# A change to a kernel

A Trainium2 kernel in raw Bass for eight cores. Each change is traced through the code before it is run; then its result is given, and at the end why.

## The inputs

From the reference program:

~~~python
kernel_name = 'mk_seq_postln_d1_jaxref_2048_4ccf0b'
~~~

The reference program's inputs, by name, type and shape, before any split over the cores:

~~~text
L0_attn_hidden_states: float32 [1, 8192, 2048]
L0_attn_wq: float32 [2048, 2048]
L0_attn_bq: float32 [2048]
L0_attn_wk: float32 [2048, 2048]
L0_attn_bk: float32 [2048]
L0_attn_wv: float32 [2048, 2048]
L0_attn_bv: float32 [2048]
L0_attn_wo: float32 [2048, 2048]
L0_attn_bo: float32 [2048]
L0_ffn_w_up: float32 [4096, 2048]
L0_ffn_w_down: float32 [2048, 4096]
~~~

## The kernel

This version passes the check below. Parts that the changes do not touch are left out, as marked.

~~~python
import math
import contextlib
import numpy as np
import concourse.bass as bass
import concourse.mybir as mybir
from concourse.ap import AP
from concourse.bass_utils import run_bass_kernel_spmd
F32 = mybir.dt.float32
BF16 = mybir.dt.bfloat16
F16 = mybir.dt.float16
F8 = mybir.dt.float8e4
AX = mybir.AluOpType
ACT = mybir.ActivationFunctionType
AXL = mybir.AxisListType
S, D, DF = 8192, 2048, 4096
NH, NCORES = 16, 8
T, NT = 1024, 8
NQ = 104
NWIN, QW, KW = 13, 8, 80
GW = NWIN * 128
NCH, NFCH = 16, 32
# ... lines 22 to 26 left out
RND = 12582912.0
# ... lines 28 to 30 left out
NXR = 64
XRW = 1792
NREST = 4 * XRW
OWN0 = 7 * 128
NPAIR = 64
class Sig:
    def __init__(self, sem, name, marks):
        self.sem, self.name, self.n = sem, name, 0
        self.marks, self.seen = marks, {}
    def up(self, inst, key=None, by=1):
        inst.then_inc(self.sem, by)
        self.n += by
        if key is not None:
            self.seen[key] = self.n
        return inst
    def dma(self, inst, key=None):
        return self.up(inst, key, 16)
# ... lines 48 to 64 left out
def _stage(inputs):
# ... lines 66 to 94 left out
    for c in range(NCORES):
# ... lines 96 to 105 left out
        for h in range(NH):
            for i in range(QW):
                for j in range(10 * i, 10 * i + 10):
                    mask[h * QW + i, 0, j] = ISQD
                    slot = (NWIN - 1) * QW + i
                    if slot < nq and q0 + (NWIN - 1) * KW + j < S:
# ... lines 112 to 115 left out
        m["xt_own"] = np.ascontiguousarray(
            own.reshape(NT, 128, NCH, 128).transpose(0, 3, 2, 1)
            .reshape(NT, 128, D))
        m["xr"] = np.ascontiguousarray(
            xr.reshape(4, XRW, NCH, 128).transpose(2, 0, 3, 1)
            .reshape(NXR, 128, XRW))
# ... lines 122 to 137 left out
def build_program(marks):
# ... lines 139 to 144 left out
    xto_d = din("xt_own", [NT, 128, D])
    xr_d = din("xr", [NXR, 128, XRW])
# ... lines 147 to 153 left out
    wup_d = din("wup", [NFCH, 128, D])
    wdn_d = din("wdn", [NFCH, 128, D])
# ... lines 156 to 158 left out
    bo_d = din("bo", [1, D])
# ... lines 160 to 166 left out
    with contextlib.ExitStack() as stk:
        ent = stk.enter_context
        def sig(name):
            s = Sig(ent(nc.semaphore(name)), name, marks)
            sigs.append(s)
            return s
        mem = ent(nc.sbuf_tensor("mem", [128, 53184], F32))
        pb = [ent(nc.psum_tensor(f"pb{i}", [128, 512], F32)) for i in range(8)]
        def at(off, cols, dt=F32):
            n = cols * {F32: 4, BF16: 2, F16: 2, F8: 1}[dt] // 4
            v = mem.ap()[:, off // 4: off // 4 + n]
            return v if dt == F32 else v.bitcast(dt)
        R1, R2, R3, R4, R5, R6 = (106496, 131072, 159744, 186368, 193024,
                                  199680)
        gsb = at(0, NCH * GW)
        wsl = [at(R1 + 8192 * i, D) for i in range(3)]
        raw = [at(R2 + 8192 * i, D) for i in range(3)]
        xpart = at(R6 + 5952, NXR)
        wpart = at(R6 + 6208, NWIN * NCH)
        xqt = at(R3, NCH * NQ)
        qsb = at(R3 + 6656, D)
        bqb = at(R3 + 14848, D)
        gsl = [at(8192 * i, D) for i in range(13)]
        rsl = [at(R3 + 8192 * i, D) for i in range(3)]
        xwt = [at(155648 + 5120 * i, NCH * KW) for i in range(6)] + \
            [at(R1 + 16384, NCH * KW)]
# ... lines 193 to 199 stand in the diff
        abc = at(R5, GW)
        mask = at(R6, 2 * (KW + 1))
        sm = at(R6 + 704, NWIN * (KW + 1))
        diag = at(R4, GW)
        onesb = at(R6 + 4928, 128, BF16)
        hh4 = at(R6 + 5952, 2048, BF16)
        ident = at(R6 + 10048, 128)
        ones = at(R6 + 10560, 128)
        ident16 = at(R6 + 11072, 128, F16)
        bkt = at(R6 + 11328, NH)
        bvt = at(R6 + 11392, NH)
        stats = at(R6 + 11456, 400)
# ... lines 212 to 217 left out
        smax, ssum, sem_, sdinv, sa = (stat(NWIN) for _ in range(5))
        csv = stat(NH)
        xs1, xs2 = stat(NH), stat(NH)
        wtot, wscale, winv, wtmp = (stat(2) for _ in range(4))
        zsq, zvar, zsd, zr, zu, zmx, hk = (stat(NT) for _ in range(7))
        tmp = stat(16)
        ytmp = stat(16)
        ysa, yqa, ysb, yqb = (stat(NT) for _ in range(4))
        o2s = stat(NT)
        negr = stat(1)
        xh = [at((0 if t < 4 else 65536) + t % 4 * 8192, D, BF16)
              for t in range(NT)]
# ... lines 230 to 236 stand in the diff
        q16 = at(114688, D, F16)
        cb = at(118784, 1024)
        sqd = at(186368, D, BF16)
        bh = at(122880, D, BF16)
        bl = at(126976, D, BF16)
        fmh = at(176128, D, BF16)
        fml = at(180224, D, BF16)
        udump = at(190464, D, BF16)
        ddump = at(40960, D, BF16)
        hq = [at(8192 * t, DF, BF16) for t in range(NT)]
        G = [at(65536 + 16384 * i, DF) for i in range(4)]
        upr = [at(155648 + 4096 * i, 2 * D, F8) for i in range(3)]
# ... lines 249 to 251 left out
        rp = [at(184320 + 2048 * i, 512) for i in range(2)]
        HL = 5
        hh = [at(188416 + 2048 * i, 512, BF16) for i in range(HL)]
        hl = [at(188416 + 2048 * i + 1024, 512, BF16) for i in range(HL)]
        dn = [at(65536 + 16384 * i, 8 * D, F8) for i in range(2)]
        yo = [184320, 192512, 155648, 98304, 106496, 114688, 122880, 163840]
        y = [at(o, D) for o in yo]
        mb = at(172032, D)
        ydump = at(180224, D, BF16)
        d_c, d_q, d_bo, d_hh = sig("d_c"), sig("d_q"), sig("d_bo"), sig("d_hh")
        d_bq = sig("d_bq")
        d_wg = [sig(f"d_wg{i}") for i in range(13)]
# ... lines 264 to 276 stand in the diff
        v_y, a_y, p_y = sig("v_y"), sig("a_y"), sig("p_y")
        def bcast_rows(src, n):
            return AP(src.tensor, src.offset, [[0, n], [1, D]])
        slot_sets = {
            "q": [(gsl[i], d_wg[i]) for i in range(13)],
            "k": [(wsl[i], d_ww[i]) for i in range(3)] +
                 [(rsl[i], d_wr[i]) for i in range(3)],
            "v": [(rsl[1], d_wr[1]), (rsl[2], d_wr[2]), (wsl[2], d_ww[2]),
                  (rsl[0], d_wr[0]), (wsl[1], d_ww[1]), (wsl[0], d_ww[0])],
            "o": [(gsl[i], d_wg[i]) for i in range(4, 8)] +
                 [(wsl[i], d_ww[i]) for i in (1, 0, 2)],
        }
# ... lines 289 to 300 left out
        for t in range(2, NT):
            ring("f", t, 4)
            ring("q", t - 2, 2)
        ring("q", NT - 2, 2)
        ring("q", NT - 1, 2)
# ... lines 306 to 323 left out
            if q < 1 or q > 3:
                return []
            a, b = 2 * (q - 1), 2 * (q - 1) + 1
            out = [(a, k) for k in range(9) if k // 2 == s - 2]
            out += [(b, k) for k in range(9) if k == s - 6]
            return out
        def flips_at(m):
            q, s = m // 16, m % 16
            if 1 <= q <= 3 and s in (7, 8):
                return [(2 * (q - 1), 2 * (s - 7) + k) for k in range(2)]
            if 1 <= q <= 3 and s == 15:
                return [(2 * (q - 1) + 1, k) for k in range(2)]
# ... lines 336 to 368 stand in the diff
            [(2, t) for t in range(8)] + [(3, t) for t in range(8)]
        def sync_prog(sp):
            def weight(i):
                src = (wq_d, wk_d, wv_d, wo_d)[i // 16]
                dst, sem = wslot(i)
                sem.dma(sp.dma_start(
                    out=dst[:, :],
                    in_=src[i % 16 * 128:i % 16 * 128 + 128, :]), i)
            d_q.dma(sp.dma_start(out=xqt[:, :], in_=xq_d), "all")
            for i in range(4):
                weight(i)
            d_c.dma(sp.dma_start(out=ident[:, :], in_=ident_d), "id")
            d_c.dma(sp.dma_start(out=bkt[:, :], in_=bk_d))
            d_c.dma(sp.dma_start(out=bvt[:, :], in_=bv_d))
            d_c.dma(sp.dma_start(out=mask[:, :], in_=mask_d), "all")
            for i in range(4, 10):
                weight(i)
            d_bq.dma(sp.dma_start(out=bqb[0:1, :], in_=bq_d), "all")
            for i in range(10, 13):
                weight(i)
            for i in range(13, 16):
                sp.wait_ge(p_at.sem, p_at["w", i - 13])
# ... lines 391 to 393 left out
            sp.wait_ge(p_at.sem, p_at["qt", 3])
            for i in range(19, 22):
                weight(i)
            for i in range(22, 32):
                sp.wait_ge(p_at.sem, p_at["w", i - 6])
                weight(i)
            def keys(w):
                if w >= 7:
                    sp.wait_ge(p_at.sem, p_at["xt", w - 7, 3])
                    sp.wait_ge(v_x.sem, v_x["wr", w - 7])
                else:
                    sp.wait_ge(p_at.sem,
                               p_at["w", (26, 27, 27, 30, 31, 31, 31)[w]])
                k = xtslot(w)
                d_xt[k].dma(sp.dma_start(out=xwt[k][:, :], in_=xwt_d[w]), w)
            for w in range(NWIN):
                keys(w)
            for i, w in ((32, 7), (33, 9), (34, 10), (35, 12)):
                sp.wait_ge(p_at.sem, p_at["xt", w, 3])
                sp.wait_ge(v_x.sem, v_x["wr", w])
                weight(i)
            for i, w in ((36, 11), (37, 12)):
                sp.wait_ge(p_at.sem, p_at["g", w, 3])
                weight(i)
# ... lines 418 to 428 stand in the diff
            sp.wait_ge(v_at.sem, v_at["band"])
            d_bp.dma(sp.dma_start(out=band_park, in_=band[0:NQ, :]), "all")
            for m in range(16):
                sp.wait_ge(a_w.sem, a_w["sgn", 0, 2 * m + 1])
                d_pk[m % 3].dma(sp.dma_start(out=wup_park[m],
                                             in_=uprb[m % 3][:, :]), m)
            for m in range(16, NPAIR):
                sp.wait_ge(p_f.sem, p_f["up", m - 3])
                if m < 19:
                    sp.wait_ge(d_pk[(m - 3) % 3].sem, d_pk[(m - 3) % 3][m - 3])
                sp.wait_ge(d_pk[m % 16 % 3].sem, d_pk[m % 16 % 3][m % 16])
                d_up[m % 3].dma(sp.dma_start(out=uprb[m % 3][:, :],
                                             in_=wup_park[m % 16]), m)
            def own(t):
                d_yi[t].dma(sp.dma_start(
                    out=y[t][:, :], in_=x_own[t * 128:(t + 1) * 128, :]), t)
            sp.wait_ge(p_f.sem, p_f["up", NPAIR - 1])
# ... lines 446 to 457 left out
            sp.wait_ge(d_bp.sem, d_bp["all"])
            d_m.dma(sp.dma_start(out=mb[:, :],
                                 in_=bcast_rows(band_park[NQ - 1:NQ, :], 128)),
                    "all")
            sp.wait_ge(v_y.sem, v_y["m", 6])
            d_m7.dma(sp.dma_start(out=mb[0:NQ, :], in_=band_park))
            d_m7.dma(sp.dma_start(
                out=mb[NQ:128, :],
                in_=bcast_rows(band_park[NQ - 1:NQ, :], 128 - NQ)), "all")
            for t in range(NT):
                sp.wait_ge(v_y.sem, v_y["y", t])
                d_yo.dma(sp.dma_start(out=y_out[t * 128:(t + 1) * 128, :],
                                      in_=y[t][:, :]), t)
            sp.wait_ge(d_yo.sem, d_yo[NT - 1])
        def gpsimd_prog(gp):
            last = {}
            for s in range(NLOAD):
                k = place(s)
                if k in last:
                    sg, key = raw_free(last[k])
# ... lines 478 to 502 stand in the diff
            seen_by = {}
            def claim(b):
                if b in seen_by:
                    s, key = seen_by[b]
                    te.wait_ge(s.sem, s[key])
            te.wait_ge(d_q.sem, d_q["all"])
            for cc in range(NCH):
                wt, sem = wslot(cc)
                te.wait_ge(sem.sem, sem[cc])
                for ns in range(4):
                    mm = te.matmul(
                        pb[ns][0:NQ, :], xqt[:, cc * NQ:(cc + 1) * NQ],
                        wt[:, ns * 512:(ns + 1) * 512],
                        start=(cc == 0), stop=False)
                if cc == NCH - 1:
                    te.wait_ge(v_at.sem, v_at["consts"])
                    te.wait_ge(d_bq.sem, d_bq["all"])
# ... lines 520 to 525 left out
            te.wait_ge(d_c.sem, d_c["all"])
# ... lines 527 to 671 left out
            te.wait_ge(d_bo.sem, d_bo["all"])
            for ns in range(4):
                claim(4 + ns)
                te.matmul(pb[4 + ns][0:NQ, :], ones[0:1, 0:NQ],
                          bob[0:1, ns * 512:(ns + 1) * 512],
# ... lines 677 to 691 left out
            p = p_z
# ... lines 693 to 707 left out
            def meanrow():
                te.wait_ge(a_z.sem, a_z["bf"])
                te.wait_ge(v_z.sem, v_z["bf"])
                for g in range(4):
                    b = bank("m", 0, g)
                    for j in range(4):
                        for ts in range(2):
                            c0 = (4 * g + j) * 128 + NQ
                            mm = te.matmul(
                                pb[b][0:128 - NQ, :],
                                (bh if ts == 0 else bl)[:, c0:c0 + 128 - NQ],
# ... lines 719 to 722 left out
            def hadx(t, g):
                b = bank("f", t, g)
                if g == 0:
                    te.wait_ge(v_z.sem, v_z["xl", t])
                for j in range(4):
                    c0 = (4 * g + j) * 128
                    for src in (xh[t], xl[t]) + ((bh, bl) if t == 7 else ()):
                        mm = te.matmul(
                            pb[b][:, :], src[:, c0:c0 + 128],
                            hh4[:, j * 512:(j + 1) * 512],
                            start=(j == 0 and src is xh[t]),
                            stop=(t == 7 and j == 3 and src is bl))
# ... lines 735 to 766 left out
            te.wait_ge(d_hh.sem, d_hh["all"])
# ... lines 768 to 771 left out
            for t in range(NT):
# ... lines 773 to 776 left out
            flipq(NT - 2)
            wsum(0, 0)
            flipq(NT - 1)
            p = p_f
            def up_proj(m):
# ... lines 782 to 785 left out
                if m < 16:
                    te.wait_ge(a_w.sem, a_w["sgn", 0, 2 * m + 1])
                else:
                    te.wait_ge(d_up[m % 3].sem, d_up[m % 3][m])
                for c in range(2):
                    for cc in range(NCH):
                        c0 = c * D + cc * 128
                        mm = te.matmul(
                            pb[b][:, c * 256:(c + 1) * 256],
                            upr[m % 3][:, c0:c0 + 128],
# ... lines 796 to 799 left out
            def had2(t, g):
# ... lines 801 to 804 left out
                for j in range(4):
                    n, c0 = n0 + j // 2, j % 2 * 256 + t % 2 * 128
                    for ts in range(2):
                        src = (hh if ts == 0 else hl)[n % HL]
                        mm = te.matmul(
                            pb[b][:, :], src[:, c0:c0 + 128],
# ... lines 811 to 835 left out
            for n, (q, t) in enumerate(downs):
# ... lines 837 to 846 left out
                for fc in range(NFCH):
                    if fc % 4 == 0 and t == 0:
                        i = 8 * q + fc // 4
                        te.wait_ge(a_w.sem, a_w["sgn", 1, i])
                    c0 = fc * 512
                    mm = te.matmul(
                        pb[b][:, :], hq[t][:, fc * 128:(fc + 1) * 128],
                        dn[q % 2][:, c0:c0 + 512],
                        start=(fc == 0), stop=(fc == NFCH - 1))
                p_y.up(mm, ("dn", q, t))
                seen_by[b] = (v_y, ("e", q, t))
        def vector_prog(ve):
            v_at.up(ve.memset(ones[:, :], 1.0))
            v_at.up(ve.memset(sm[:, :], 0.0))
            v_at.up(ve.memset(onesb[0:1, :], 1.0))
# ... lines 862 to 871 stand in the diff
                ve.wait_ge(d_xt[k].sem, d_xt[k][w])
                v_x.up(ve.tensor_reduce(
                    wpart[:, w * NCH:(w + 1) * NCH],
                    apx(xwt[k], 0, [[KW, NCH], [1, KW]]), AXL.X,
                    AX.add), ("wr", w))
            add_tiles(0, 17)
            v = v_at
            ve.wait_ge(p_at.sem, p_at["w", 15])
            for ns in range(2):
                c = slice(ns * 512, (ns + 1) * 512)
                v.up(ve.tensor_copy(qsb[0:NQ, c], pb[ns][0:NQ, :]), ("q", ns))
            ve.wait_ge(d_c.sem, d_c["all"])
            v.up(ve.tensor_copy(ident16[:, :], ident[:, :]))
            for k in range(4):
                ve.wait_ge(p_at.sem, p_at["qt", k])
                v.up(ve.tensor_copy(qtt[:, k * 4 * NQ:(k + 1) * 4 * NQ],
                                    pb[4 + k][:, 0:4 * NQ]), ("qt", k))
            for k in range(4):
                ve.wait_ge(p_at.sem, p_at["beta", k])
# ... lines 891 to 895 left out
            def softmax(bi, tiles):
                w0, nb = SBATCH[bi]
                n1 = KW + 1
                full = apx(sm, w0 * n1, [[n1, nb], [1, n1]])
                body = apx(sm, w0 * n1, [[n1, nb], [1, KW]])
                em = apx(sm, w0 * n1 + KW, [[n1, nb]])
                cut = [s[:, w0:w0 + nb] for s in (smax, ssum, sem_, sdinv, sa)]
                ve.wait_ge(v.sem, v.n)
                ve.wait_ge(p_at.sem, p_at["s", w0 + nb - 1])
                n0 = nb - (1 if bi == NB - 1 else 0)
                v.up(ve.tensor_tensor(
                    apx(sm, w0 * n1, [[n1, n0], [1, KW]]),
                    apx(pb[bi % 2].ap(), 0, [[KW, n0], [1, KW]]),
                    apx(mask, 0, [[0, n0], [1, KW]]), AX.mult),
                    ("s", bi) if bi < NB - 1 else None)
                if bi == NB - 1:
                    v.up(ve.tensor_tensor(
                        sm[:, (NWIN - 1) * n1:(NWIN - 1) * n1 + KW],
                        pb[bi % 2][:, (nb - 1) * KW:nb * KW],
                        mask[:, n1:n1 + KW], AX.mult), ("s", bi))
                ve.wait_ge(v.sem, v.n)
                v.up(ve.tensor_reduce(cut[0], full, AXL.X, AX.max))
                ve.wait_ge(v.sem, v.n)
                v.up(ve.tensor_tensor(full, full, apx(smax, w0, [[1, nb], [0, n1]]),
                                      AX.subtract),
                     ("d", bi))
                add_tiles(*tiles)
                ve.wait_ge(a_at.sem, a_at["e", bi])
                v.up(ve.tensor_reduce(cut[1], full, AXL.X, AX.add))
                v.up(ve.tensor_copy(cut[2], em))
                ve.wait_ge(v.sem, v.n)
                v.up(ve.scalar_tensor_tensor(cut[1], cut[2], float(S - n1),
                                             cut[1], AX.mult, AX.add))
                ve.wait_ge(v.sem, v.n)
                v.up(ve.reciprocal(cut[3], cut[1]))
                v.up(ve.tensor_tensor(
                    body, body, apx(sem_, w0, [[1, nb], [0, KW]]),
                    AX.subtract))
                ve.wait_ge(v.sem, v.n)
                v.up(ve.tensor_tensor(cut[4], cut[2], cut[3], AX.mult))
                v.up(ve.tensor_tensor(
# ... lines 937 to 968 stand in the diff
                ve.wait_ge(v.sem, v.n)
                v.up(ve.tensor_tensor(xs1[:, c], xs1[:, c], xs2[:, c],
                                      AX.add))
                ve.wait_ge(v.sem, v.n)
                v.up(ve.tensor_scalar(
                    apx(gsb, 4 * g * GW + (NWIN - 1) * 128 + QW - 1,
                        [[GW, 4], [QW, NH]]),
                    apx(xs1, 4 * g, [[1, 4], [0, NH]]), 1.0 / S, None,
                    AX.mult), ("cs", g))
            ve.wait_ge(v_x.sem, v_x["wr", NWIN - 1])
            v.up(ve.tensor_reduce(
                xs2[:, :], apx(wpart, 0, [[1, NCH], [NCH, NWIN]]), AXL.X,
                AX.add))
            ve.wait_ge(a_at.sem, a_at["g", NWIN - 1, 3])
            colsum(0)
            v.up(ve.tensor_tensor(
                apx(diag, 0, [[128, NWIN], [1, 128]]),
                apx(ident, 0, [[0, NWIN], [1, 128]]),
# ... lines 987 to 993 stand in the diff
                           0.0))
            ve.wait_ge(p_at.sem, p_at["w", 47])
            for b in range(4):
                v.up(ve.tensor_copy(csv[:, 4 * b:4 * b + 4],
                                    apx(pb[b].ap(), NQ - 1, [[NQ, 4]])))
            ve.wait_ge(v.sem, v.n)
            for h in range(NH):
                v.up(ve.scalar_tensor_tensor(
                    apx(ctxt, h * NQ, [[QW, NWIN], [1, QW]]),
                    apx(abc, h * QW, [[128, NWIN], [1, QW]]),
                    csv[:, h:h + 1],
                    apx(pb[h // 4].ap(), h % 4 * NQ, [[QW, NWIN], [1, QW]]),
                    AX.mult, AX.add), ("cx", h) if h < NH - 1 else "cx")
            def low(t):
# ... lines 1008 to 1016 stand in the diff
                c = slice(ns * 512, (ns + 1) * 512)
                v.up(ve.tensor_copy(band[0:NQ, c], pb[4 + ns][0:NQ, :]),
                     "band")
            def recip(v, dst, src, scr):
                ve.wait_ge(v.sem, v.n)
                v.up(ve.reciprocal(dst, src))
                ve.wait_ge(v.sem, v.n)
                v.up(ve.tensor_tensor(scr, src, dst, AX.mult))
                ve.wait_ge(v.sem, v.n)
                v.up(ve.tensor_scalar(scr, scr, -1.0, 2.0, AX.mult, AX.add))
                ve.wait_ge(v.sem, v.n)
                v.up(ve.tensor_tensor(dst, dst, scr, AX.mult))
                ve.wait_ge(v.sem, v.n)
            def wsum(m):
                ve.wait_ge(a_w.sem, a_w["abs", m, 31])
                v_w.up(ve.tensor_reduce(wtot[:, m:m + 1],
                                        wabs[:, 32 * m:32 * m + 32],
                                        AXL.X, AX.add), ("sum", m))
            def wscl(m, b):
                c = slice(m, m + 1)
                ve.wait_ge(p_w.sem, p_w[m])
                v_w.up(ve.tensor_scalar(wscale[:, c], pb[b][:, 0:1], WMEAN,
                                        EPS, AX.mult, AX.max), ("tot", m))
                recip(v_w, winv[:, c], wscale[:, c], wtmp[:, c])
            def wround(m, j):
                s = sgn_slot(m, j)
                k = place(s)
                ve.wait_ge(d_r[k].sem, d_r[k][s])
# ... lines 1045 to 1051 stand in the diff
                c0 = 4 * k * 128
                ve.wait_ge(a_z.sem, a_z["bh", k])
                v.up(ve.scalar_tensor_tensor(
                    apx(bl, c0, [[128, 4], [1, NQ]]),
                    apx(pb[zb["b", 0, k]].ap(), 0, [[NQ, 4], [1, NQ]]), 1.0,
                    apx(bh, c0, [[128, 4], [1, NQ]]),
                    AX.bypass, AX.subtract), ("bl", k))
            ve.wait_ge(v.sem, v.n)
            v.up(ve.tensor_copy(apx(bl, NQ, [[128, NCH], [1, 128 - NQ]]),
                                apx(bl, NQ - 1, [[128, NCH], [0, 128 - NQ]])),
                 "bf")
            for g in range(4):
                c = slice(g * 512, (g + 1) * 512)
                ve.wait_ge(a_z.sem, a_z["mh", g])
# ... lines 1066 to 1073 stand in the diff
                if g == 1:
                    ve.wait_ge(v.sem, v.n)
                one = cb[:, g // 2 * 512:g // 2 * 512 + 512]
                two = pb[zb["f", t, g]][:, :]
                o = (g - 1) * 512
                v.up(ve.tensor_tensor(fc_[:, o:o + 512], one, two, AX.add))
                v.up(ve.tensor_tensor(fc_[:, o + 512:o + 1024], one, two,
                                      AX.subtract), ("bf", t, g))
            def bsum(t):
                ve.wait_ge(v.sem, v.n)
                v.up(ve.tensor_tensor(fb[:, 0:1024], fc_[:, 0:1024],
                                      fc_[:, 1024:2048], AX.add))
                v.up(ve.tensor_tensor(fb[:, 1024:2048], fc_[:, 0:1024],
# ... lines 1087 to 1089 left out
            def peak(t):
                c = slice(t, t + 1)
                ve.wait_ge(v.sem, v.n)
                v.up(ve.tensor_reduce(zmx[:, c], fb[:, :], AXL.X, AX.max,
# ... lines 1094 to 1097 left out
            def quant(t):
# ... lines 1099 to 1108 left out
                if t >= 1:
                    ve.wait_ge(p_z.sem, p_z["xq", t - 1, 1])
# ... lines 1111 to 1115 left out
            for t in range(NT):
                peak(t)
                if t < NT - 1:
# ... lines 1119 to 1126 left out
                if t < NT - 1:
# ... lines 1128 to 1179 left out
            def piece(t, k):
# ... lines 1181 to 1190 left out
                elif k == 1:
                    v_f.up(ve.tensor_tensor(odd, even, odd, AX.subtract))
                elif k == 2:
# ... lines 1194 to 1197 left out
                elif k == 3:
# ... lines 1199 to 1202 left out
                elif k == 4:
                    v_f.up(ve.tensor_reduce(tmp[:, 8:9], TT[:, :], AXL.X,
                                            AX.max, apply_absolute_value=True))
                elif k == 5:
                    v_f.up(ve.tensor_reduce(tmp[:, 9:11], even, AXL.X, AX.max,
                                            apply_absolute_value=True))
                elif k == 6:
                    v_f.up(ve.tensor_reduce(tmp[:, 11:12], tmp[:, 8:11],
                                            AXL.X, AX.max))
                    ve.wait_ge(v_f.sem, v_f.n)
                    v_f.up(ve.tensor_scalar(tmp[:, 12:13], tmp[:, 11:12],
                                            hk[:, c], EPS, AX.mult, AX.max))
                    recip(v_f, tmp[:, 13:14], tmp[:, 12:13], tmp[:, 14:15])
                    v_f.up(ve.tensor_scalar(tmp[:, 15:16], tmp[:, 13:14],
                                            hk[:, c], 127.0, AX.mult,
                                            AX.mult))
                    v_f.up(ve.tensor_scalar(o2s[:, c], tmp[:, 12:13],
# ... lines 1220 to 1225 stand in the diff
                        apx(hq16, 0, [[2048, 2], [1, 1024]]), even,
                        tmp[:, 15:16], RND16, AX.mult, AX.add), ("fin", t))
                else:
                    v_f.up(ve.tensor_scalar(
                        apx(hq16, 1024, [[2048, 2], [1, 1024]]), tt,
                        tmp[:, 15:16], RND16, AX.mult, AX.add), ("q", t))
            v = v_z
            for m in range(NSTEP):
                if m < 14:
                    wround(0, 2 * m + 4)
                    wround(0, 2 * m + 5)
                if m >= 1 and blocks_at(m - 1) and blocks_at(m - 1)[1] >= 4:
# ... lines 1238 to 1304 left out
            for t in range(NT):
# ... lines 1306 to 1310 left out
                if t < 7:
                    ve.wait_ge(d_m.sem, d_m["all"])
# ... lines 1313 to 1315 left out
            ve.wait_ge(d_m7.sem, d_m7["all"])
# ... lines 1317 to 1346 left out
            for t in range(NT):
                if t + 1 < NT:
                    evict(25 + t)
                norm(t)
        def scalar_prog(se):
            a = a_at
            se.wait_ge(p_at.sem, p_at["w", 15])
            for ns in range(2, 4):
                c = slice(ns * 512, (ns + 1) * 512)
                a.up(se.activation(qsb[0:NQ, c], pb[ns][0:NQ, :], ACT.Copy),
                     ("q", ns))
            for h in range(NH):
                for k in range(4):
                    b = (4 + h * 4 + k) % 8
                    se.wait_ge(p_at.sem, p_at["gq", h, k] if k < 3
                               else p_at["w", 16 + h])
                    a.up(se.activation(
# ... lines 1364 to 1366 left out
                        ACT.Copy), ("gq", h, k))
# ... lines 1368 to 1372 left out
            def probs(bi):
# ... lines 1374 to 1376 left out
                se.wait_ge(p_at.sem, p_at["ET", bi])
                a.up(se.activation(ets[0:KW, w0 * 128:(w0 + nb) * 128],
                                   pb[2 + bi % 2][0:KW, 0:nb * 128],
                                   ACT.Copy), ("ET", bi))
            def turn(w):
                for k in range(4):
                    se.wait_ge(p_at.sem, p_at["xt", w, k])
                    a.up(se.activation(
                        xws[w % 2][0:KW, k * 512:(k + 1) * 512],
                        pb[4 + k][0:KW, :], ACT.Copy), ("xt", w, k))
            def mix(w):
                for k in range(4):
                    se.wait_ge(p_at.sem, p_at["g", w, k])
                    a.up(se.activation(
# ... lines 1391 to 1398 stand in the diff
                probs(bi)
                for w in range(w0, w0 + nb):
                    if 2 <= w + 1 < NWIN:
                        turn(w + 1)
# ... lines 1403 to 1408 stand in the diff
                n = 512 if i < 3 else 128
                se.wait_ge(p_at.sem, p_at["a", i])
                a.up(se.activation(abc[:, i * 512:i * 512 + n],
                                   pb[4 + i][:, 0:n], ACT.Copy,
                                   scale=float(S)), ("a", i))
            def wabsum(m, k):
                s = abs_slot(m, k)
# ... lines 1416 to 1428 stand in the diff
                k = place(sgn_slot(m, j))
                se.wait_ge(v_w.sem, v_w["rnd", m, j])
                if m == 0:
                    c0, dst = j % 2 * D, upr[j // 2 % 3]
                    if j // 2 >= 3 and j % 2 == 0:
                        o = j // 2 - 3
                        se.wait_ge(d_pk[o % 3].sem, d_pk[o % 3][o])
                        se.wait_ge(p_f.sem, p_f["up", o])
                else:
# ... lines 1438 to 1444 stand in the diff
            wabsum(0, 0)
            wabsum(0, 1)
            for h in range(NH):
                se.wait_ge(v_at.sem, v_at["cx", h] if h < NH - 1
                           else v_at["cx"])
# ... lines 1450 to 1467 stand in the diff
                    apx(bh, 4 * k * 128, [[128, 4], [1, NQ]]),
                    apx(pb[zb["b", 0, k]].ap(), 0, [[NQ, 4], [1, NQ]]),
                    ACT.Copy), ("bh", k))
            se.wait_ge(a.sem, a.n)
# ... lines 1472 to 1486 stand in the diff
                    se.wait_ge(v_z.sem, v_z["bf", t - 1, 3])
                a.up(se.activation(cb[:, g * 256:g * 256 + 512],
                                   pb[zb["f", t, g]][:, :], ACT.Copy),
                     ("f", t, g))
            def square(t):
                se.wait_ge(v_z.sem, v_z["fb", t])
                if t >= 1:
                    se.wait_ge(a.sem, a.seen["sq", t - 1])
                a.up(se.activation(sqd[:, :], fb[:, :], ACT.Square,
                                   accum_out=zsq[:, t:t + 1]), ("sq", t))
            def root(t):
                se.wait_ge(v_z.sem, v_z["var", t])
                a.up(se.activation(zsd[:, t:t + 1], zvar[:, t:t + 1],
                                   ACT.Sqrt), ("sd", t))
            def ints(t):
                for k in range(2):
                    se.wait_ge(p_z.sem, p_z["xq", t, k])
                    a.up(se.activation(
                        apx(xq[t // 2], 8 * k * 256 + t % 2 * 128,
                            [[256, 8], [1, 128]]),
                        apx(pb[zb["q", t, k]].ap().bitcast(F16), 0,
                            [[128, 8], [1, 128]]),
                        ACT.Copy, bias=-RND16), ("xq", t, k))
            block(0, 0)
# ... lines 1511 to 1524 stand in the diff
            ints(NT - 1)
            wsign(0, 2)
            wsign(0, 3)
            def relu(m):
                se.wait_ge(p_f.sem, p_f["up", m])
                if m >= 2:
                    se.wait_ge(v_f.sem, v_f["lo", m - 2])
                    se.wait_ge(a_f.sem, a_f.seen["sq", m - 2])
                a_f.up(se.activation(rp[m % 2][:, :], pb[m % 3][:, :],
                                     ACT.Relu), ("r", m))
                se.wait_ge(a_f.sem, a_f.n)
                a_f.up(se.activation(rp[m % 2][:, :], rp[m % 2][:, :],
                                     ACT.Square), ("sq", m))
            def keep(t, g):
# ... lines 1539 to 1541 left out
                a_f.up(se.activation(G[t % 4][:, g * 512:(g + 1) * 512],
                                     pb[hb[t, g]][:, :], ACT.Copy),
                       ("g", t, g))
            def ints2(t, k, b):
                se.wait_ge(p_f.sem, p_f["t", t, k])
                a_f.up(se.activation(hq[t][:, k * 1024:(k + 1) * 1024],
                                     pb[b].ap().bitcast(F16), ACT.Copy,
                                     bias=-RND16), ("hqk", t, k))
            for m in range(NSTEP):
# ... lines 1551 to 1559 left out
                if 16 <= m < 48:
                    wabsum(1, m - 16)
# ... lines 1562 to 1572 left out
            def sums(t, lo, hi, s, qq, key):
                se.wait_ge(a.sem, a.n)
                a.up(se.activation(ydump[:, lo:hi], y[t][:, lo:hi],
                                   ACT.Identity, accum_out=s[:, t:t + 1]))
                se.wait_ge(a.sem, a.n)
                a.up(se.activation(ydump[:, lo:hi], y[t][:, lo:hi],
                                   ACT.Square, accum_out=qq[:, t:t + 1]),
                     (key, t))
            for t in range(NT):
# ... lines 1582 to 1586 left out
            for t in range(NT):
# ... lines 1588 to 1609 left out
~~~

## The check

Each version is built for the chip and then run in the instruction-level simulator with its race detector on. The run must end, and the outputs must be finite and agree with the reference within bounds. A version can fail by a data race, a semaphore race, a deadlock, NaN or inf, wrong values, a read of memory that it has not written, or a refusal by the build. The simulator fills memory that was never written with NaN and refuses most reads of bytes that still belong to an earlier tile.

## Change 1, to the kernel above

~~~diff
--- before.py
+++ after.py
@@ -193,7 +193,7 @@
         xws = wsl[0:2]
         ctxt = at(R3, NCH * NQ)
         band = at(R3 + 6656, D)
-        bob = at(R3 + 14848, D)
+        bob = at(24576, D)
         qtt = at(R4, NH * NQ)
         ets = at(R4, GW)
         beta = at(R5, GW)
@@ -230,7 +230,8 @@
         xl = [at((0 if t < 4 else 65536) + t % 4 * 8192 + 4096, D, BF16)
               for t in range(NT)]
         early = [at(8192 * i, D) for i in range(4)]
-        ring7 = early + [raw[1], raw[2], raw[0]]
+        slots = early + [raw[1], raw[2], raw[0]] + \
+            [at(49152, D), at(57344, D), at(167936, D)]
         xq = [at(32768 + 8192 * q, NCH * 256, BF16) for q in range(4)]
         fb = at(98304, D)
         fc_ = at(106496, D)
@@ -264,13 +265,14 @@
         d_ww = [sig(f"d_ww{i}") for i in range(3)]
         d_wr = [sig(f"d_wr{i}") for i in range(3)]
         d_xt = [sig(f"d_xt{i}") for i in range(7)]
-        d_r = [sig(f"d_r{i}") for i in range(7)]
+        d_r = [sig(f"d_r{i}") for i in range(10)]
         d_bp = sig("d_bp")
         d_pk = [sig(f"d_pk{i}") for i in range(3)]
         d_up = [sig(f"d_up{i}") for i in range(3)]
         d_yi = [sig(f"d_yi{i}") for i in range(NT)]
         d_m, d_m7, d_yo = sig("d_m"), sig("d_m7"), sig("d_yo")
         v_x, v_at, a_at, p_at = sig("v_x"), sig("v_at"), sig("a_at"), sig("p_at")
+        a_x = sig("a_x")
         v_w, a_w, p_w = sig("v_w"), sig("a_w"), sig("p_w")
         v_z, a_z, p_z = sig("v_z"), sig("a_z"), sig("p_z")
         v_f, a_f, p_f = sig("v_f"), sig("a_f"), sig("p_f")
@@ -336,33 +338,41 @@
             if 2 <= q <= 4 and s == 0:
                 return [(2 * (q - 2) + 1, 2 + k) for k in range(2)]
             return []
-        NLOAD, KEEP0, KEEP1, PRE = 190, 7, 3, 4
+        KEEP0, KEEP1, PRE = 8, 3, 2
+        UP0 = 72 + 32 - KEEP0
+        SUM1 = UP0 + 32
+        DN0 = SUM1 + 32 - KEEP1
+        NLOAD = DN0 + 32
+        ON_ACT = (31, 33, 34, 39, 42, 45, 48, 51, 54, 56, 58, 60, 62)
         def raw_free(s):
             if s < 64:
-                return v_x, ("x", s)
+                return a_x if s in ON_ACT else v_x, ("x", s)
             if s < 64 + PRE:
                 return a_w, ("abs", 0, s - 64)
             if s < 72 + PRE:
                 return v_z, ("xl", s - 64 - PRE)
-            if s < 97:
+            if s < UP0:
                 return a_w, ("abs", 0, s - 72)
-            if s < 129:
-                return a_w, ("sgn", 0, s - 97)
-            if s < 158:
-                return a_w, ("abs", 1, s - 129)
-            return a_w, ("sgn", 1, s - 158)
+            if s < SUM1:
+                return a_w, ("sgn", 0, s - UP0)
+            if s < DN0:
+                return a_w, ("abs", 1, s - SUM1)
+            return a_w, ("sgn", 1, s - DN0)
         def abs_slot(m, k):
             if m == 0:
                 return 64 + k if k < PRE else 72 + k
-            return 129 + k
+            return SUM1 + k
         def sgn_slot(m, c):
-            return (97 if m == 0 else 158) + c
+            return (UP0 if m == 0 else DN0) + c
         def place(s):
-            if s < 97:
+            if s < 72 + PRE:
                 return 4 + (s - 1) % 3
-            if s < 129:
-                return (s - 97) % 7
-            return 4 + (s - 129) % 3
+            if s < UP0:
+                return (5, 6, 4, 7, 8, 5, 6, 4, 9, 7, 8, 5, 6, 4, 9, 7, 8,
+                        5, 6, 4, 9, 5)[s - 72 - PRE]
+            if s < SUM1:
+                return (0, 1, 2, 3, 6, 4, 9, 5)[(s - UP0) % 8]
+            return 4 + (s - SUM1) % 3
         downs = [(0, t) for t in range(3)] + [(1, t) for t in range(3)] + \
             [(0, 3), (0, 4), (1, 3), (1, 4)] + \
             [(0, t) for t in range(5, 8)] + [(1, t) for t in range(5, 8)] + \
@@ -418,11 +428,11 @@
             for i in range(38, 48):
                 sp.wait_ge(p_at.sem, p_at["w", i - 6])
                 weight(i)
+                if i == 42:
+                    d_bo.dma(sp.dma_start(out=bob[0:1, :], in_=bo_d), "all")
             for i in range(48, 54):
                 sp.wait_ge(p_at.sem, p_at["w", i - 10])
                 weight(i)
-            sp.wait_ge(p_at.sem, p_at["w", 45])
-            d_bo.dma(sp.dma_start(out=bob[0:1, :], in_=bo_d), "all")
             for i in range(54, 64):
                 sp.wait_ge(p_at.sem, p_at["w", i - 7])
                 weight(i)
@@ -478,25 +488,30 @@
                     gp.wait_ge(sg.sem, sg[key])
                 elif k < 4:
                     gp.wait_ge(p_z.sem, p_z["f", k, 3])
+                elif 7 <= k < 9:
+                    gp.wait_ge(p_at.sem, p_at["w", 50 + k])
+                elif k == 9:
+                    gp.wait_ge(p_z.sem, p_z["b", 3])
+                    gp.wait_ge(d_bp.sem, d_bp["all"])
                 if s == 64 + PRE:
                     gp.wait_ge(v_at.sem, v_at["cs", 3])
                     d_hh.dma(gp.dma_start(out=hh4[:, :], in_=hh4_d), "all")
                 last[k] = s
-                dst = ring7[k][:, :]
+                dst = slots[k][:, :]
                 if s < 64:
-                    dst, src = ring7[k][:, 0:XRW], xr_d[s]
+                    dst, src = slots[k][:, 0:XRW], xr_d[s]
                 elif s < 64 + PRE:
                     src = wup_d[(s - 64 + KEEP0) % 32]
                 elif s < 72 + PRE:
                     src = xto_d[s - 64 - PRE]
-                elif s < 104:
+                elif s < UP0 + KEEP0:
                     src = wup_d[(s - 72 + KEEP0) % 32]
-                elif s < 129:
-                    src = wup_d[s - 97]
-                elif s < 161:
-                    src = wdn_d[(s - 129 + KEEP1) % 32]
+                elif s < SUM1:
+                    src = wup_d[s - UP0]
+                elif s < DN0 + KEEP1:
+                    src = wdn_d[(s - SUM1 + KEEP1) % 32]
                 else:
-                    src = wdn_d[s - 158]
+                    src = wdn_d[s - DN0]
                 d_r[k].dma(gp.dma_start(out=dst, in_=src), s)
         def tensor_prog(te):
             p = p_at
@@ -862,10 +877,12 @@
             v_at.up(ve.memset(negr[:, :], -RND), "consts")
             def add_tiles(lo, hi):
                 for j in range(lo, hi):
+                    if j in ON_ACT:
+                        continue
                     k = place(j)
                     ve.wait_ge(d_r[k].sem, d_r[k][j])
                     v_x.up(ve.tensor_reduce(
-                        xpart[:, j:j + 1], ring7[k][:, 0:XRW], AXL.X,
+                        xpart[:, j:j + 1], slots[k][:, 0:XRW], AXL.X,
                         AX.add), ("x", j))
             def add_window(w):
                 k = xtslot(w)
@@ -937,32 +954,34 @@
                     body, body, apx(sdinv, w0, [[1, nb], [0, KW]]),
                     AX.mult), ("E", bi))
             add_tiles(17, 29)
+            for w in range(3):
+                add_window(w)
+            add_tiles(29, 31)
             ve.wait_ge(p_at.sem, p_at["w", 31])
             v.up(ve.memset(ets[64:128, :], 0.0), "ets")
-            for w in range(3):
-                add_window(w)
-                add_tiles(29 + w, 30 + w)
             softmax(0, (32, 33))
             for w in range(3, 6):
                 add_window(w)
-                add_tiles(30 + w, min(35, 31 + w))
-            softmax(1, (35, 36))
-            add_tiles(36, 40)
+            add_tiles(35, 36)
+            softmax(1, (36, 37))
+            add_tiles(37, 44)
             for w in range(6, 9):
                 add_window(w)
-            softmax(2, (40, 41))
-            add_tiles(41, 46)
+            softmax(2, (44, 45))
+            add_tiles(46, 53)
             for w in range(9, 11):
                 add_window(w)
-            softmax(3, (46, 47))
-            add_tiles(47, 52)
+            softmax(3, (53, 54))
+            add_tiles(55, 58)
             for w in range(11, NWIN):
                 add_window(w)
-            softmax(4, (52, 53))
-            add_tiles(53, 59)
+            softmax(4, (59, 60))
+            add_tiles(61, NXR)
             def colsum(g):
                 c = slice(4 * g, 4 * g + 4)
-                ve.wait_ge(v_x.sem, v_x["x", 16 * g + 15])
+                ve.wait_ge(v_x.sem, v_x["x", (15, 30, 47, 63)[g]])
+                if g >= 1:
+                    ve.wait_ge(a_x.sem, a_x["x", (31, 45, 62)[g - 1]])
                 v.up(ve.tensor_reduce(
                     xs1[:, c], apx(xpart, 16 * g, [[4, 4], [1, 4]]), AXL.X,
                     AX.add))
@@ -987,7 +1006,6 @@
                 apx(sa, 0, [[1, NWIN], [0, 128]]), AX.mult), "dg")
             colsum(1)
             colsum(2)
-            add_tiles(59, NXR)
             colsum(3)
             ve.wait_ge(a_at.sem, a_at["a", 3])
             v.up(ve.memset(apx(abc, (NWIN - 1) * 128 + QW - 1, [[QW, NH]]),
@@ -1008,9 +1026,9 @@
                 k = place(64 + PRE + t)
                 ve.wait_ge(a_z.sem, a_z["xh", t])
                 v_z.up(ve.scalar_tensor_tensor(
-                    xl[t][:, :], ring7[k][:, :], 1.0, xh[t][:, :],
+                    xl[t][:, :], slots[k][:, :], 1.0, xh[t][:, :],
                     AX.bypass, AX.subtract), ("xl", t))
-            for t in range(6):
+            for t in range(NT):
                 low(t)
             ve.wait_ge(p_at.sem, p_at["w", 63])
             for ns in range(4):
@@ -1045,7 +1063,7 @@
                 if m == 0 and j < KEEP0:
                     ve.wait_ge(a_w.sem, a_w["abs", 0, 32 - KEEP0 + j])
                 v_w.up(ve.tensor_scalar(
-                    ring7[k][:, :], ring7[k][:, :], winv[:, m:m + 1], RND,
+                    slots[k][:, :], slots[k][:, :], winv[:, m:m + 1], RND,
                     AX.mult, AX.add), ("rnd", m, j))
             v = v_z
             for k in range(4):
@@ -1066,8 +1084,6 @@
                 v.up(ve.scalar_tensor_tensor(
                     fml[0:1, c], pb[zb["m", 0, g]][0:1, :], 1.0,
                     fmh[0:1, c], AX.bypass, AX.subtract), ("ml", g))
-            for t in range(6, NT):
-                low(t)
             def bfly(t, g):
                 ve.wait_ge(a_z.sem, a_z["f", t, g - 1])
                 ve.wait_ge(p_z.sem, p_z["f", t, g])
@@ -1220,6 +1236,8 @@
                                             zsd[:, c], 1.0 / 127.0, AX.mult,
                                             AX.mult))
                 elif k == 7:
+                    if t == 0:
+                        ve.wait_ge(a_w.sem, a_w["sgn", 0, 31])
                     if t >= 1:
                         ve.wait_ge(p_f.sem, p_f["t", t - 1, 3])
                     v_f.up(ve.tensor_scalar(
@@ -1391,8 +1409,17 @@
                         apx(gsb, 4 * k * GW + w * 128, [[GW, 4], [1, 128]]),
                         apx(pb[4 + k].ap(), 0, [[128, 4], [1, 128]]),
                         ACT.Copy), ("g", w, k))
+            def xsum(j):
+                k = place(j)
+                se.wait_ge(d_r[k].sem, d_r[k][j])
+                a_x.up(se.activation(
+                    slots[k][:, 0:XRW], slots[k][:, 0:XRW], ACT.Identity,
+                    accum_out=xpart[:, j:j + 1]), ("x", j))
             turn(0)
+            xsum(31)
             turn(1)
+            xsum(33)
+            xsum(34)
             exps(0)
             for bi in range(NB):
                 w0, nb = SBATCH[bi]
@@ -1403,6 +1430,8 @@
                     mix(w)
                     if w == 0:
                         exps(1)
+                    if w < 10:
+                        xsum(ON_ACT[3 + w])
                 if bi + 2 < NB:
                     exps(bi + 2)
             for i in range(4):
@@ -1416,13 +1445,13 @@
                 slot = place(s)
                 kept = 32 - (KEEP0, KEEP1)[m]
                 se.wait_ge(d_r[slot].sem, d_r[slot][s])
-                out = ring7[slot] if k < kept else (udump, ddump)[m]
+                out = slots[slot] if k < kept else (udump, ddump)[m]
                 if m == 1 and k == kept:
                     se.wait_ge(p_f.sem, p_f["up", 31])
                 if k > kept:
                     se.wait_ge(a_w.sem, a_w.n)
                 a_w.up(se.activation(
-                    out[:, :], ring7[slot][:, :], ACT.Abs,
+                    out[:, :], slots[slot][:, :], ACT.Abs,
                     accum_out=wabs[:, 32 * m + k:32 * m + k + 1]),
                     ("abs", m, k))
             def wsign(m, j):
@@ -1438,7 +1467,7 @@
                     c0, dst = j % 8 * D, dn[j // 8 % 2]
                     if j % 8 == 0 and j >= 16:
                         se.wait_ge(p_y.sem, p_y["dn", j // 8 - 2, 7])
-                a_w.up(se.activation(dst[:, c0:c0 + D], ring7[k][:, :],
+                a_w.up(se.activation(dst[:, c0:c0 + D], slots[k][:, :],
                                      ACT.Sign, bias=negr[:, :],
                                      saturate=False),
                        ("sgn", m, j))
@@ -1450,18 +1479,18 @@
                 c = slice(h * NQ, (h + 1) * NQ)
                 a.up(se.activation(ctxt[:, c], ctxt[:, c], ACT.Identity,
                                    bias=bvt[:, h:h + 1]), ("cx", h))
-            wabsum(0, 2)
-            wabsum(0, 3)
             a = a_z
             def high(t):
                 k = place(64 + PRE + t)
                 se.wait_ge(d_r[k].sem, d_r[k][64 + PRE + t])
-                if t == 0:
-                    se.wait_ge(p_at.sem, p_at["w", 47])
-                a.up(se.activation(xh[t][:, :], ring7[k][:, :], ACT.Copy),
+                if t in (0, 3):
+                    se.wait_ge(p_at.sem, p_at["w", 47 if t == 0 else 48])
+                a.up(se.activation(xh[t][:, :], slots[k][:, :], ACT.Copy),
                      ("xh", t))
-            for t in range(6):
+            for t in range(NT):
                 high(t)
+            for k in range(2, 5):
+                wabsum(0, k)
             for k in range(4):
                 se.wait_ge(p_z.sem, p_z["b", k])
                 a.up(se.activation(
@@ -1472,15 +1501,14 @@
             a.up(se.activation(apx(bh, NQ, [[128, NCH], [1, 128 - NQ]]),
                                apx(bh, NQ - 1, [[128, NCH], [0, 128 - NQ]]),
                                ACT.Copy), "bf")
-            high(6)
+            wabsum(0, 5)
             for g in range(4):
                 c = slice(g * 512, (g + 1) * 512)
                 se.wait_ge(p_z.sem, p_z["m", g])
                 a.up(se.activation(fmh[0:1, c], pb[zb["m", 0, g]][0:1, :],
                                    ACT.Copy), ("mh", g))
-            high(7)
-            wabsum(0, 4)
-            wabsum(0, 5)
+            wabsum(0, 6)
+            wabsum(0, 7)
             def block(t, g):
                 se.wait_ge(p_z.sem, p_z["f", t, g])
                 if t >= 1 and g == 0:
@@ -1511,14 +1539,15 @@
             block(0, 2)
             for t in range(NT):
                 square(t)
+                wabsum(0, 8 + 3 * t)
                 if t < NT - 1:
                     block(t + 1, 0)
                     block(t + 1, 2)
                 root(t)
                 if t >= 1:
                     ints(t - 1)
-                for k in range(6 + 4 * t, min(32, 10 + 4 * t)):
-                    wabsum(0, k)
+                wabsum(0, 9 + 3 * t)
+                wabsum(0, 10 + 3 * t)
             se.wait_ge(d_bp.sem, d_bp["all"])
             wsign(0, 0)
             wsign(0, 1)
~~~

### Trace

1. Hunks in order.
 - `bob` moves from 174592 to 24576.
 - `ring7` becomes `slots`: three new places, k7 at 49152, k8 at 57344 and k9 at 167936.
 - `d_r` grows to 10 and `a_x` is added.
 - Load numbering: KEEP0 8, PRE 2, UP0 96, SUM1 128, DN0 157, NLOAD 189; `ON_ACT` is added, `raw_free` and `place` are rewritten.
 - `d_bo` is issued after weight 42.
 - gpsimd gets first-use waits for k7, k8 and k9, and new source ranges.
 - DVE skips `ON_ACT` tiles, reorders `add_tiles`, changes the `colsum` waits, runs `low` for all t early, and waits on `sgn 0,31` in piece 7.
 - ACT gets `xsum`, an earlier `high`, and respread `wabsum` calls.

2. Bytes of `bob`. Row 0 of 24576..32768 lies in gsb. A chunk is GW*4 = 6656 bytes, so chunks 3 (19968..26624) and 4 (26624..33280) are touched. Are they still being read? Weight 42 waited for `p_at["w", 36]`. With V weight i reading chunk i-32, w36 is chunk 4, so the wait is just enough. The V loop itself is left out.

3. Next writers of those bytes: `xh[3]` at 24576 and `xl[3]` at 28672. `high(3)` waits for w 48. In the printed TE lines the bias matmul follows the `d_bo` wait, and its continuation is left out. With the bias ahead of w48, TensorE's in-order matmul completion (the Trainium skill, on TensorE) makes w48 cover the `bob` reads. `low(3)` waits for `xh,3`. `xh[0..2]` end at 24576 and need only w47. `xh[4..7]` at 65536..98304 are clear of the "o" weights, which end at 65536.

4. Numbering. x tiles are s 0..63; summed wup tiles are 64 and 65 (rows 8, 9); xto is 66..73; s 74..95 are rows 10..31, and the `place` list has 22 entries, 95-74+1 = 22. s 96..103 take (s-64)%32 = 0..7, and `abs_slot(0,24+j)` = 96+j = `sgn_slot(0,j)`. s 104 gives row 8. s 128..156 give wdn rows 3..31 and s 157..159 give 0..2. The last is 188, row 31. All agree.

5. Tile coverage in phase x. DVE sums 0..30, 32, 35, 36, 37, 38, 40, 41, 43, 44, 46, 47, 49, 50, 52, 53, 55, 57, 59, 61, 63. ACT sums 31, 33, 34, then `ON_ACT[3+w]` for w 0..9, which is 39..62. Together they are all 64, once each. Group ends are 30/31, 47/45 and 63/62, matching `colsum`. Each `xpart` column therefore has a wait before its read.

6. Deadlock through the ring of three? Load s needs s-3 freed. `xsum(34)` needs 31 (ACT, earlier), and loads 32 and 33 need DVE 29 and 30, which stand before softmax 0. `xsum(39)` follows `exps(1)`: load 39 needs DVE 36, issued inside softmax 1 after `("d",1)` and before its wait on `e`. `xsum(42)` needs 37 and 38 freed, after softmax 1, whose `e` is already issued. With batches of 3, 3, 3, 2, 2 windows, as the DVE window loops indicate, `xsum(48)` needs 44, inside softmax 2 after `d`, and ACT has already done `exps(2)`. `xsum(56)` needs 53, `xsum(58)` needs 55, and `xsum(62)` needs 59, inside softmax 4 after `d`, with `exps(4)` issued before. No cycle.

7. Is in-place `xsum` ordered with the next DMA? `raw_free` returns `a_x` for those tiles and gpsimd waits on it. Operands are ACT fp32 in SBUF with an accumulator output, which is legal.

8. `hh4` lies over `xpart`. Its DMA at s 66 waits for `cs,3`, which follows `a_x` 62 and DVE 63. Ordered.

9. k7 and k8 are gsl[6] and gsl[7]. The "o" rotation has seven slots: 50, 57 use gsl[6] and 51, 58 use gsl[7]. The waits `p_at["w", 50 + k]` are w57 and w58, the last readers. Afterwards they hold abs 5, 11, 17 (k7) and 6, 12, 18 (k8). `xq[2]` has the bytes of k7 and is first written by `ints(4)` in iteration t=5; abs 17 and 18 are issued at t=3. Same engine write after write: does anything order it? `ints(4)` waits for `p_z["xq",4,k]`, which comes through DVE quant behind ACT results such as `sd,4`, issued after abs 17; the Trainium skill calls the ScalarE queue strict FIFO. `xq[3]` is written later still.

10. k9, 167936..176128, overlaps `band` (166400..174592). First use is s 82, waiting for `p_z["b",3]` and `d_bp["all"]`, which are both readers of band. `upr` ends at 155648+12288 = 167936, so it only touches. `fmh` starts at 176128. Can this wait stall forever? The `band` store and the `b` matmuls need no later abs; abs 10 is first wanted at t=0 of the loop, after `block(0,2)`. It closes.

11. k9 in the sign phase holds j = 6, 14, 22, 30. The `hq16` address is left out; the new DVE wait on `sgn 0,31` precedes its t=0 write and covers j=30. DVE issues `wround(0,31)` at m=13, and pieces are scheduled from q≥1, so ACT can reach sgn 31 without that piece.

12. `low` and `high` for t 6, 7 now run early. xto7 is s 73, k4, freed by xto4 at s 70 through `xl,4`. `high(t)` precedes each on ACT and `low` needs nothing later. Then abs 2, 3, 4 (s 74, 75, 76) need `xl` 5, 6, 7, supplied without ACT beyond `high(7)`.

13. `wabsum` coverage: 0, 1; 2..4; 5; 6, 7; then 8+3t..10+3t for t 0..7 gives 8..31. Kept tiles from 24 write `udump`, with `a_w.n` waits for k>24. s 96 at k0 waits for `f,0,3` and is read at t=5. s 104 waits for `sgn 0,0`; the rotation of eight repeats consistently. s 128 at k4 follows s 125 (sgn 29).

14. Weighing: every new region has a closing wait in print or a tight matching index. The riskiest access is `bob` at 24576 between gsb chunk 4 and `xh[3]`, closed by w36 before the load and w48 before the overwrite; the unprinted spots are the V loop, the bias position and the `hq16` address. The forecast is that the version passes.

Verdict before the run: it passes the check (chance of passing: 82 in 100).

### Result

The version passed the check. It also gave the right result on a Trainium2 chip.

## Why change 1 passed

A near version failed with a data race:

~~~text
RaceCondition: Single-core race (core 0)
WRITE(mem) without proper synchronization with prior op READ(mem) which is PE instruction #1370, but this WRITE is only synchronized with PE instructions through #1334. The current op is SDMA packets on SWDGE queue 0 (qPoolDynamic) engines 0,1,2,3,4,5,6,7,8,9,10,11,12,13,14,15 (#83 on engine 0).
Prior Instruction I-2500 :  PE Matmult out=[dt.float32@pb4_set+312:[[512, 128], [1, 104]]] in=[dt.float32@mem_set+52432:[[53184, 104], [1, 104]], dt.float32@mem_set+41984:[[53184, 104], [1, 128]]] start_tensor_calc=True stop_tensor_calc=True is_transpose=True tile_size=(128, 128) tile_position=(0, 0)  update:S[p_z]++1
[cut]
~~~

From that version to this one:

~~~diff
--- before.py
+++ after.py
@@ -492,4 +492,5 @@
                     gp.wait_ge(p_at.sem, p_at["w", 50 + k])
                 elif k == 9:
+                    gp.wait_ge(p_z.sem, p_z["b", 3])
                     gp.wait_ge(d_bp.sem, d_bp["all"])
                 if s == 64 + PRE:
~~~

The place where the near version broke is slot 9, `at(167936, D)`. It covers bytes 167936 to 176128, while `band` is `at(R3 + 6656, D)`, 166400 to 174592. Its first load is s = 82, by the `place` list.

The line that keeps it right is `gp.wait_ge(p_z.sem, p_z["b", 3])`. PE reads band in the transposes behind the `b` groups, and the DMA must not overwrite band before they finish.

The near version kept only `d_bp["all"]`. That load waits for the store of band, which itself waits for `v_at["band"]`; it says nothing about later PE reads. The Pool queue's other waits before s = 82 reach only abs 4, the free of s = 76. ACT issues `wabsum(0, 4)` before its waits on `p_z["b", k]`.

The message fits. PE reads `mem_set+41984`, which is byte 167936, column 384 of band. It writes `pb4_set+312` (3 × 104) as a transpose that raises `p_z`. The SDMA write was ordered only through PE #1334, while the read was #1370. The message numbers the write #83 on engine 0. Counted from 0, the loads s = 0 to 81 and the `hh4` DMA make 83 DMAs before s = 82, and no other slot covers byte 167936.

The rule, that a write needs an ordering against a prior read on another engine, comes from the message. The Trainium skill's TensorE page says matmuls complete in program order, so the last `b` group covers the earlier ones.

The trace in hindsight. The forecast was right. Step 10 decided it, naming both readers of band.

Step 3 has two false phrases. "`xh[0..2]` end at 24576": `xh[2]` is 16384 to 20480, and it is `xl[2]` that ends at 24576. "the "o" weights, which end at 65536": only the `gsl[4]` to `gsl[7]` part does; the set also uses the three `wsl` places, 106496 to 131072. Neither touches `xh[4..7]`.

Steps 2, 3 and 11 leaned on the left-out V loop, bias matmul and `hq16` address. Step 6 inferred the batch sizes and step 9 the quant chain. The pass shows no race or deadlock in the checked run at those places.

To carry over. When a DMA slot is laid over a live buffer, list every reader of that buffer and check that the slot's first load waits for each; here the completed store of `band` did not cover PE's transposes of it.
